# A change to a kernel

A Trainium2 kernel in raw Bass. Each change is traced through the code before it is run; then its result is given, and at the end why.

## The inputs

From the reference program:

~~~python
kernel_name = 'mk_conv_attn_hybrid_d2_conv_nhwc256_r4_ff904c'
~~~

The reference program's inputs, by name, type and shape:

~~~text
x: float32 [2, 16, 16, 64]
L0_conv_in_proj_w: float32 [64, 256]
L0_conv_conv_w: float32 [128, 128, 3, 3]
L0_conv_conv_b: float32 [128]
L0_conv_xproj_w: float32 [192, 128]
L0_conv_dt_w: float32 [4, 128, 16]
L0_conv_dt_b: float32 [4, 128]
L0_conv_A_logs: float32 [4, 128, 16]
L0_conv_Ds: float32 [4, 128]
L0_conv_out_proj_w: float32 [128, 64]
L1_attn_Wq: float32 [64, 64]
L1_attn_bq: float32 [64]
L1_attn_Wk: float32 [64, 64]
L1_attn_bk: float32 [64]
L1_attn_Wv: float32 [64, 64]
L1_attn_bv: float32 [64]
L1_ffn_router_w: float32 [8, 64]
L1_ffn_w1: float32 [8, 682, 64]
L1_ffn_w2: float32 [8, 64, 682]
L1_ffn_w3: float32 [8, 682, 64]
~~~

## The kernel

This version passes the check below. Parts that the changes do not touch are left out, as marked.

~~~python
import concourse.bass as bass
from concourse import mybir
from contextlib import ExitStack
FP32 = mybir.dt.float32
BF16 = mybir.dt.bfloat16
FP32R = mybir.dt.float32r
ALU = mybir.AluOpType
ACT = mybir.ActivationFunctionType
AX = mybir.AxisListType
B, H, W, C = 2, 16, 16, 64
L = H * W
T = B * L
P = 128
NT = T // P
D = 2 * C
N = 16
# ... lines 17 to 19 left out
E = 8
HID = 682
BODY = 4
LAG = 4
PAIRS = E // 2
STEPS = -(-2 * HID // P)
SHARED = HID // P
CUT = HID - SHARED * P
GROUPS = SHARED + 1
ORDER = [t for j in range(SHARED) for t in (j, SHARED + 1 + j)] + [SHARED]
TAPS = 9
WARM_UP = 10
# ... lines 32 to 37 stand in the diff
def hybrid_kernel(nc, x_grp, x_chan, x_tok, in_proj, conv_w, conv_b, xproj, dt_wb, a_logs, d_skip,
                  out_proj, w_qkv, w_router, w_up, w_down, out):
    ctx = ExitStack()
    with ctx:
        def sb(name, shape, dt=FP32):
            return ctx.enter_context(nc.sbuf_tensor(name, shape, dt))
        def sem(name):
            return ctx.enter_context(nc.semaphore(name))
        ps = ctx.enter_context(nc.psum_tensor("ps", [P, 8, 512], FP32))
        xg = sb("xg", [B * G, 2 * L])
        xc = sb("xc", [C, T])
        xt = sb("xt", [P, NT, C])
# ... lines 50 to 59 left out
        w_out = sb("w_out", [D, C])
        wqkv = sb("wqkv", [C + 1, 3, C])
        w_rt = sb("w_rt", [C, E])
# ... lines 63 to 65 left out
        ident = sb("ident", [P, P])
        flip = sb("flip", [D, D])
        sel_row = sb("sel_row", [3 * 2 * N, 2 * N], BF16)
        sel_grp = sb("sel_grp", [B * G, B, G, 2])
        band = sb("band", [P, 2, WIN])
        rank = sb("rank", [P, E])
        st_g = sb("st_g", [B * G, 6])
        mr_g = sb("mr_g", [B * G, 2])
        sd_g = sb("sd_g", [B * G, 1])
        mr_c = sb("mr_c", [C, B, 2])
        xn = sb("xn", [C, T])
        xpad = sb("xpad", [D, B, H + 2, W + 2])
        zs = sb("zs", [D, T])
        u = sb("u", [D, K, T])
        d_cross = sb("d_cross", [D, K // 2, D])
        dtr = sb("dtr", [2 * R + 1, K // 2, T])
        bc = sb("bc", [3 * 2 * N, 2, T], BF16)
        minus = sb("minus", [3 * 2 * N, 2 * 3 * 2 * N], BF16)
        ex = sb("ex", [D, K, T])
        rd = sb("rd", [D, 3, T])
        delta = sb("delta", [D, 2, T])
        du = sb("du", [D, 2, T])
        rings = sb("rings", [D, 4, BODY * T])
        da = rings[:, 0].rearrange("p (q b l) -> p q b l", q=BODY, b=B)
        hs, cs, hc = (rings[:, r].rearrange("p (q t) -> p q t", q=BODY) for r in (1, 2, 3))
        gated = rings[:].rearrange("p r (q t) -> p (r q) t", q=BODY)
        yg = sb("yg", [D, T])
        t1 = sb("t1", [P, NT, C])
        t2 = sb("t2", [P, NT, C])
        st = sb("st", [P, NT, 6])
        mv = sb("mv", [P, NT, 2])
        sd = sb("sd", [P, NT])
        rs = sb("rs", [P, NT])
        dm = sb("dm", [P, NT, C])
# ... lines 100 to 117 stand in the diff
        lo = sb("lo", [P, NT, E])
        le = sb("le", [P, NT, E])
        pb = sb("pb", [P, NT, E])
        g1 = sb("g1", [P, NT])
        g2 = sb("g2", [P, NT])
        g3 = sb("g3", [P, NT])
        m1 = sb("m1", [P, NT])
        m2 = sb("m2", [P, NT])
        key = sb("key", [P, NT, E])
        oh1 = sb("oh1", [P, NT, E])
        oh2 = sb("oh2", [P, NT, E])
        pb2 = sb("pb2", [P, NT, E])
        gate = sb("gate", [P, NT, E])
        si = sb("si", [P, 2, T])
        gl = sb("gl", [P, 4, T])
        ysb = sb("ysb", [P, T])
# ... lines 134 to 138 left out
        warm = gl[:, 0, 0:T // 2].bitcast(BF16)
        x_in, xc_in, xt_in, win_in, conv_in, prm_in, qkv_in, out_in = (
            sem(n) for n in ("x_in", "xc_in", "xt_in", "win_in", "conv_in", "prm_in", "qkv_in", "out_in"))
        raw_in = [sem(f"raw_in{i}") for i in range(2)]
        down_in = [sem(f"down_in{i}") for i in range(2)]
        slot_ready = [sem(f"slot_ready{i}") for i in range(2)]
        w_rounded, fT_kept = (sem(n) for n in ("w_rounded", "fT_kept"))
        stored = sem("stored")
        pool_step = sem("pool_step")
        dve_step = sem("dve_step")
        warm_set = sem("warm_set")
        dt_zero = sem("dt_zero")
        shared_zero = sem("shared_zero")
        pad_zero = sem("pad_zero")
        dtr_set = sem("dtr_set")
        rounding_ready = sem("rounding_ready")
        above_kept = sem("above_kept")
        da_zero = sem("da_zero")
        all_but_ln = sem("all_but_ln")
        sd_ready, mr_ready, mrc_ready, mrc_copied, xn_ready = (
            sem(n) for n in ("sd_ready", "mr_ready", "mrc_ready", "mrc_copied", "xn_ready"))
        flip_ready = sem("flip_ready")
        xi_ready, xi_padded, conv_ready, u_ready, z_done = (
            sem(n) for n in ("xi_ready", "xi_padded", "conv_ready", "u_ready", "z_done"))
        dtr_ready, dtr_kept, proj_ready, rest_ready, part_kept = (
            sem(n) for n in ("dtr_ready", "dtr_kept", "proj_ready", "rest_ready", "part_kept"))
        aexp_ready, aneg_ready, diag_ready = (sem(n) for n in ("aexp_ready", "aneg_ready", "diag_ready"))
        dt_ready, abs_ready, ex_ready, log_ready, delta_ready, du_ready = (
            sem(n) for n in ("dt_ready", "abs_ready", "ex_ready", "log_ready", "delta_ready", "du_ready"))
        b_ready, b_used, c_ready, c_kept, da_ready, scanned, weighted, summed = (
            sem(n) for n in ("b_ready", "b_used", "c_ready", "c_kept", "da_ready", "scanned",
                             "weighted", "summed"))
# ... lines 171 to 181 stand in the diff
        up_ready, silu_ready, glu_ready, down_done, y_kept, yT_ready, y_added, res_ready = (
            sem(n) for n in ("up_ready", "silu_ready", "glu_ready", "down_done", "y_kept", "yT_ready",
                             "y_added", "res_ready"))
        def tile_rows(s):
            return min(P, 2 * HID - ORDER[s] * P)
        def groups_through(S):
            return GROUPS * (S // STEPS) + S % STEPS // 2 + 1
# ... lines 189 to 209 left out
        BANK_B, BANK_XP, BANK_C, BANK_Y = 0, 2, 4, 6
# ... lines 211 to 213 left out
        BANK_WARM = 4
        PRM_IN = 16 * 7
        BANK_H, BANK_O = 0, 6
        @block.sync
        def _(sp):
# ... lines 219 to 231 left out
            sp.dma_start(xt[:], x_tok).then_inc(xt_in, 16)
            sp.dma_start(w_out[:], out_proj).then_inc(out_in, 16)
            sp.dma_start(wqkv[:], w_qkv).then_inc(qkv_in, 16)
            sp.dma_start(w_rt[:], w_router).then_inc(qkv_in, 16)
# ... lines 236 to 239 left out
            def load_down(pair):
                first, second, to = w_down[2 * pair], w_down[2 * pair + 1], wdn[:, pair % 2]
                own = P - CUT
                full = (HID - own) // P
                last = HID - own - full * P
                for dst, src in (
                        (to[:, 0:SHARED, :], first[0:SHARED * P].rearrange("(j p) c -> p j c", p=P)),
                        (to[0:CUT, SHARED, :], first[SHARED * P:HID]),
# ... lines 248 to 251 left out
                    sp.dma_start(dst, src).then_inc(down_in[pair % 2], 16)
# ... lines 253 to 266 left out
        def _(pool):
            done = [0]
            def step(ins):
                done[0] += 1
                ins.then_inc(pool_step, 1)
# ... lines 272 to 296 left out
            for k in range(K):
                half, odd = k // 2, k % 2
                for col, row in [(0, 2 * R + N * odd), (N, 2 * R + 2 * N + N * odd)]:
                    for copy in range(3):
                        at = col + 2 * N * copy
# ... lines 302 to 311 left out
            def rounding_of(k, part):
                rounding = rd[:, k % 3, :]
                if part == 0:
# ... lines 315 to 317 left out
                    nc.gpsimd.tensor_scalar(rounding, ex[:, k, :], 1.0, -1.0, ALU.add, ALU.add).then_inc(rounding_ready, 1)
                else:
                    pool.wait_ge(rounding_ready, 2 * k - 1)
                    nc.gpsimd.tensor_tensor(rounding, ex[:, k, :], rounding, ALU.subtract).then_inc(rounding_ready, 1)
            def prepare(k, part):
                rounding = rd[:, k % 3, :]
                if part == 0:
                    pool.wait_ge(rounding_ready, 2 * k)
                    pool.wait_ge(above_kept, k)
                    nc.gpsimd.tensor_tensor(rounding, above[k], rounding, ALU.add).then_inc(all_but_ln, 1)
                elif part == 1:
                    pool.wait_ge(all_but_ln, k)
                    pool.wait_ge(log_ready, k + 1)
                    nc.gpsimd.tensor_tensor(delta[:, k % 2, :], rounding, lg[k], ALU.add).then_inc(delta_ready, 1)
                elif part == 2:
                    pool.wait_ge(delta_ready, k + 1)
                    pool.wait_ge(u_ready, (3, 2, 4)[k - 1])
                    nc.gpsimd.tensor_tensor(du[:, k % 2, :], delta[:, k % 2, :], u[:, k, :], ALU.mult).then_inc(du_ready, 1)
            def low_piece(piece, n):
# ... lines 337 to 339 left out
                nc.gpsimd.tensor_tensor(wup[low], wraw[low], wup[low].bitcast(FP32), ALU.subtract).then_inc(slot_ready[0], 1)
                pool.wait_ge(slot_ready[0], piece + 1)
            def body(k, i):
                for q in range(BODY):
# ... lines 344 to 348 left out
                    nc.gpsimd.tensor_tensor(hc[:, q], hs[:, q], cs[:, q], ALU.mult).then_inc(weighted, 1)
# ... lines 350 to 395 left out
        def _(act):
            nc.scalar.preload_act_table_set("sqrt_and_others")
            act.wait_ge(dve_step, 3)
# ... lines 399 to 402 left out
            for b in range(B):
                last = nc.scalar.activation(xpad[:, b, 1:H + 1, 1:W + 1],
                                            ps[:, 0, b * L:(b + 1) * L].rearrange("p (h w) -> p h w", h=H), ACT.Copy)
                last.then_inc(xi_padded, 1)
# ... lines 407 to 410 left out
            nc.scalar.activation(u[:, 0, :], ps[:, 2, :], ACT.Silu, bias=b_conv[:]).then_inc(u_ready, 1)
            def by_columns(ap, inner):
                return ap.rearrange(f"p (b {inner}) -> p b w h", b=B, h=H, w=W)
            nc.scalar.activation(by_columns(u[:, 2, :], "w h"), by_columns(ps[:, 2, :], "h w"), ACT.Silu,
                                 bias=b_conv[:]).then_inc(u_ready, 1)
            def keep_dtr(half):
                act.wait_ge(dtr_ready, half + 1)
                nc.scalar.activation(dtr[0:2 * R, half, :], ps[0:2 * R, BANKS_DTR[half], :], ACT.Copy).then_inc(dtr_kept, 1)
            def keep_part(k, part):
# ... lines 420 to 423 left out
                nc.scalar.activation(bc[:, k % 2, :], ps[0:6 * N, BANK_XP, :], ACT.Copy).then_inc(part_kept, 1)
# ... lines 425 to 430 left out
            def exp_part(k):
                act.wait_ge(abs_ready, k + 1)
                nc.scalar.activation(ex[:, k, :], ex[:, k, :], ACT.Exp, scale=-1.0).then_inc(ex_ready, 1)
            def log_part(k):
                act.wait_ge(ex_ready, k + 1)
                nc.scalar.activation(lg[k], ex[:, k, :], ACT.Ln, bias=1.0).then_inc(log_ready, 1)
            def keep_flipped(k):
                act.wait_ge(flip_ready, (k + 1) // 2)
                nc.scalar.activation(u[:, k, :], ps[:, BANK_XP, :], ACT.Copy).then_inc(u_ready, 1)
            keep_dtr(0)
            nc.scalar.preload_act_table_set("exp_and_others")
            nc.scalar.activation(a_exp[:], a_log[:], ACT.Exp).then_inc(aexp_ready, 1)
            exp_part(0)
            exp_part(1)
            nc.scalar.preload_act_table_set("natural_log")
            log_part(0)
            log_part(1)
            nc.scalar.preload_act_table_set("exp_and_others")
            def body(k, i):
                if isinstance(i, int) and i == 0:
                    act.wait_ge(delta_ready, k + 1)
                for q in range(BODY):
# ... lines 453 to 455 left out
                    nc.scalar.activation(da[:, q, :, 1:L],
                                         delta[:, k % 2, :].rearrange("p (b l) -> p b l", b=B)[:, :, 1:L], ACT.Exp,
                                         scale=a_neg[:, bass.ds(k * N + col, 1)]).then_inc(da_ready, 1)
                    if k == 0 and n == 1:
                        keep_above(1)
                    if q % 2:
                        g = k * N // 2 + BODY // 2 * i + q // 2
                        two = slice(q - 1, q + 1)
                        act.wait_ge(c_ready, g + 1)
                        wait(act, weighted, k * N + BODY * i + q - BODY + 1)
                        nc.scalar.activation(cs[:, two], ps[:, BANK_C:BANK_C + 2, :], ACT.Copy).then_inc(c_kept, 1)
# ... lines 467 to 485 left out
                    elif k == 1:
                        if n == N + 6:
                            nc.scalar.preload_act_table_set("natural_log")
                            log_part(2)
                            log_part(3)
                            nc.scalar.preload_act_table_set("exp_and_others")
                        elif n in (N + 3, N + 10, N + 13):
                            keep_part(2, (N + 3, N + 10, N + 13).index(n))
                    elif k == 2:
                        if n == 2 * N + 2:
# ... lines 496 to 501 stand in the diff
                        nc.scalar.activation(wup[:, half // 2, half % 2], wraw[:, half // 2, half % 2],
                                             ACT.Copy).then_inc(w_rounded, 1)
            act.wait_ge(aneg_ready, 1)
            act.wait_ge(da_zero, 1)
            states_loop(nc.scalar, body, written_out=range(K))
            nc.scalar.preload_act_table_set("sqrt_and_others")
            act.wait_ge(var_ready, NT)
# ... lines 509 to 534 stand in the diff
                wait(act, yT_ready, pair)
                nc.scalar.activation(ysb[:], ps[:, BANK_O + pair % 2, :], ACT.Copy).then_inc(y_kept, 1)
            for pair in range(PAIRS):
                for s in range(STEPS):
                    S = STEPS * pair + s
                    rows = tile_rows(s)
                    act.wait_ge(up_ready, S + 1)
# ... lines 542 to 547 stand in the diff
        @block.vector
        def _(dve):
            done = [0]
            def chain(ins):
                done[0] += 1
                ins.then_inc(dve_step, 1)
                dve.wait_ge(dve_step, done[0])
            nc.vector.memset(gl[:, 0, 0:T // 2], 0.0).then_inc(warm_set, 1)
# ... lines 556 to 558 left out
            chain(nc.vector.bn_stats(st_g[:], xg[:]))
            chain(nc.vector.bn_aggr(mr_g[:], st_g[:]))
            chain(nc.vector.tensor_scalar(mr_g[:, 1:2], mr_g[:, 1:2], 1e-5, None, ALU.add))
            dve.wait_ge(sd_ready, 1)
            nc.vector.reciprocal(mr_g[:, 1:2], sd_g[:]).then_inc(mr_ready, 1)
            dve.wait_ge(mrc_ready, 1)
            nc.vector.tensor_copy(mr_c[:], ps[0:C, 7, 0:2 * B].rearrange("p (b s) -> p b s", b=B)).then_inc(mrc_copied, 1)
            dve.wait_ge(mrc_copied, 1)
            dve.wait_ge(xc_in, 16)
            for b in range(B):
                last = nc.vector.tensor_scalar(xn[:, b * L:(b + 1) * L], xc[:, b * L:(b + 1) * L], mr_c[:, b, 0:1],
                                               mr_c[:, b, 1:2], ALU.subtract, ALU.mult)
                last.then_inc(xn_ready, 1)
            nc.vector.memset(wdn[:, :, SHARED:SHARED + 2, :], 0.0).then_inc(shared_zero, 1)
# ... lines 573 to 578 stand in the diff
                chain(nc.vector.tensor_scalar(d_cross[:, half, :], ident[:], dsk[:, 2 * half:2 * half + 1], None, ALU.mult))
                nc.vector.scalar_tensor_tensor(d_cross[:, half, :], flip[:], dsk[:, 2 * half + 1:2 * half + 2],
                                               d_cross[:, half, :], ALU.mult, ALU.add).then_inc(diag_ready, 1)
            def step(ins):
                done[0] += 1
                ins.then_inc(dve_step, 1)
                return done[0]
            def body(k, i):
                if isinstance(i, int) and i == 0:
                    dve.wait_ge(du_ready, k + 1)
                def times_b(q):
                    n = k * N + BODY * i + q
                    dve.wait_ge(b_ready, n + 1)
                    nc.vector.tensor_tensor(driven(q), driven(q), du[:, k % 2, :], ALU.mult).then_inc(b_used, 1)
                def scan(q):
# ... lines 594 to 597 left out
                    nc.vector.tensor_tensor_scan(hs[:, q, :], da[:, q].rearrange("p b l -> p (b l)"),
                                                 driven(q), 0.0, ALU.mult, ALU.add).then_inc(scanned, 1)
# ... lines 600 to 619 left out
            nc.vector.tensor_scalar(a_neg[:], a_exp[:], -1.0, None, ALU.mult).then_inc(aneg_ready, 1)
# ... lines 621 to 623 left out
            chain(nc.vector.tensor_scalar(rounding, ex[:, 0, :], 1.0, -1.0, ALU.add, ALU.add))
            chain(nc.vector.tensor_tensor(rounding, ex[:, 0, :], rounding, ALU.subtract))
            mark = step(nc.vector.scalar_tensor_tensor(rounding, ps[:, BANKS_DT[0], :], 0.0, rounding, ALU.max, ALU.add))
            keep_first_part(2)
            dve.wait_ge(dve_step, mark)
            dve.wait_ge(log_ready, 1)
            nc.vector.tensor_tensor(delta[:, 0, :], rounding, lg[0], ALU.add).then_inc(delta_ready, 1)
            dve.wait_ge(delta_ready, 1)
            dve.wait_ge(u_ready, 1)
            nc.vector.tensor_tensor(du[:, 0, :], delta[:, 0, :], u[:, 0, :], ALU.mult).then_inc(du_ready, 1)
            states_loop(nc.vector, body)
            dve.wait_ge(y_ready, 1)
            dve.wait_ge(z_done, 1)
# ... lines 637 to 649 stand in the diff
                    aggregated.then_inc(var_ready, 1)
                dve.wait_ge(var_ready, NT * turn)
                chain(nc.vector.tensor_tensor(dm[:], src[:], over(mv[:, :, 0], C), ALU.subtract))
                dve.wait_ge(sdt_ready, turn)
                chain(nc.vector.reciprocal(rs[:], sd[:]))
                for b in range(B):
                    two = slice(2 * b, 2 * b + 2)
                    if turn == 1:
                        normed = nc.vector.tensor_tensor(tn[:, two], dm[:, two], rs[:, two].unsqueeze(2).broadcast_to([P, 2, C]),
                                                         ALU.mult)
                    else:
                        normed = nc.vector.tensor_tensor(
# ... lines 662 to 700 stand in the diff
                chain(nc.vector.tensor_reduce(g2[:], le[:], AX.X, ALU.add))
                chain(nc.vector.reciprocal(g3[:], g2[:]))
                chain(nc.vector.tensor_tensor(pb[:], le[:], over(g3[:], E), ALU.mult))
            def largest(src, top):
                chain(nc.vector.tensor_reduce(top[:], src[:], AX.X, ALU.max))
                chain(nc.vector.tensor_tensor(key[:], src[:], over(top[:], E), ALU.is_equal))
                chain(nc.vector.tensor_tensor(key[:], key[:], ranks, ALU.mult))
            def lowest_index(one_hot):
                chain(nc.vector.tensor_reduce(g1[:], key[:], AX.X, ALU.max))
                chain(nc.vector.tensor_tensor(one_hot[:], key[:], over(g1[:], E), ALU.is_equal))
            def renorm():
                chain(nc.vector.tensor_tensor(g2[:], m1[:], m2[:], ALU.add))
                chain(nc.vector.tensor_scalar(g2[:], g2[:], 1e-9, None, ALU.add))
                chain(nc.vector.reciprocal(g3[:], g2[:]))
            def gate_step(s):
# ... lines 716 to 719 left out
                elif s == 2:
                    lowest_index(oh1)
                    chain(nc.vector.scalar_tensor_tensor(pb2[:], oh1[:], -4.0, pb[:], ALU.mult, ALU.add))
                elif s == 3:
                    largest(pb2, m2)
                elif s == 4:
                    lowest_index(oh2)
                    chain(nc.vector.tensor_tensor(oh1[:], oh1[:], oh2[:], ALU.add))
                elif s == 5:
                    renorm()
                elif s == 6:
                    chain(nc.vector.tensor_tensor(pb[:], pb[:], over(g3[:], E), ALU.mult))
                    chain(nc.vector.tensor_tensor(gate[:], oh1[:], pb[:], ALU.mult))
            def add_pair(pair):
                dve.wait_ge(yT_ready, pair + 1)
                g_ap = gate[:, :, 2 * pair:2 * pair + 2].unsqueeze(3).broadcast_to([P, NT, 2, C])
                nc.vector.tensor_tensor(gy[:], ps[:, BANK_O + pair % 2, :].rearrange("p (t e c) -> p t e c", t=NT, e=2),
                                        g_ap, ALU.mult).then_inc(y_added, 1)
                dve.wait_ge(y_added, 2 * pair + 1)
                if pair < PAIRS - 1:
                    nc.vector.tensor_tensor(acc[:], acc[:], gy[:], ALU.add).then_inc(y_added, 1)
                    dve.wait_ge(y_added, 2 * pair + 2)
            def low_piece(piece):
                dve.wait_ge(w_rounded, rounds_through(1))
                low = (slice(C, 2 * C), 1, piece // 2, piece % 2)
                nc.vector.tensor_tensor(wup[low], wraw[low], wup[low].bitcast(FP32), ALU.subtract).then_inc(slot_ready[1], 1)
            dve.wait_ge(acc_set, 2)
            for pair in range(PAIRS):
                for s in range(STEPS):
                    S = STEPS * pair + s
                    rows = tile_rows(s)
                    dve.wait_ge(silu_ready, S + 1)
                    if S >= GATED:
# ... lines 753 to 758 stand in the diff
                        gate_step(s - 4)
                    elif s == 5:
                        add_pair(pair - 1)
            chain(nc.vector.tensor_tensor(t1[:], acc[:, :, 0, :], acc[:, :, 1, :], ALU.add))
            add_pair(PAIRS - 1)
            chain(nc.vector.tensor_tensor(t2[:], gy[:, :, 0, :], gy[:, :, 1, :], ALU.add))
            nc.vector.tensor_tensor(res[:], t1[:], t2[:], ALU.add).then_inc(res_ready, 1)
        @block.tensor
        def _(pe):
            def keep_warm(count, bank=BANK_WARM):
                for _ in range(count):
                    nc.tensor.matmul(ps[:, bank, :], warm[:, 0:P], warm[:], start=True, stop=True)
            pe.wait_ge(warm_set, 1)
            keep_warm(WARM_UP)
            pe.wait_ge(mr_ready, 1)
            pe.wait_ge(pool_step, 6)
            for b in range(B):
                last = nc.tensor.matmul(ps[0:C, 7, 2 * b:2 * b + 2], sel_grp[:, b].rearrange("p g c -> p (g c)"),
                                        mr_g[:], start=True, stop=True)
            last.then_inc(mrc_ready, 1)
            keep_warm(2)
            pe.wait_ge(xn_ready, B)
# ... lines 781 to 784 left out
            pe.wait_ge(xi_padded, B)
            pe.wait_ge(conv_in, 16)
            for tap in range(TAPS):
                last = nc.tensor.matmul(ps[:, 2, :], w_conv[:, tap, :],
                                        xpad[:, :, tap // 3:tap // 3 + H, tap % 3:tap % 3 + W],
                                        start=(tap == 0), stop=(tap == TAPS - 1))
            last.then_inc(conv_ready, 1)
# ... lines 792 to 794 left out
            def project(k):
                nc.tensor.matmul(ps[0:6 * N, BANK_XP if k else BANK_B, :], w_rep[:, k, :], u[:, 2 * (k // 2), :], start=True,
                                 stop=True).then_inc(proj_ready, 1)
            def take_off(k, part):
                pe.wait_ge(part_kept, 3 * k + part)
                nc.tensor.matmul(ps[0:6 * N, BANK_XP if k else BANK_B, :], minus[:, bass.ds(6 * N * part - 6 * N, 6 * N)],
                                 bc[:, k % 2, :], start=False, stop=True, skip_group_check=True).then_inc(rest_ready, 1)
# ... lines 802 to 806 left out
            def sum_state(q, n):
                wait(pe, weighted, n + 1)
                last_state = isinstance(n, int) and n == K * N - 1
                nc.tensor.matmul(ps[:, BANK_Y, :], ident[:], hc[:, q % BODY, :], start=False,
                                 stop=last_state).then_inc(y_ready if last_state else summed, 1)
            def body(k, i):
                peeled = i if isinstance(i, int) else None
                if peeled == 0:
                    pe.wait_ge(part_kept, 3 * (k + 1))
                for q in range(BODY):
                    n = k * N + BODY * i + q
                    if k == 0 and n == 2:
                        pe.wait_ge(delta_ready, 1)
                        keep_warm(5, BANKS_DT[0])
# ... lines 821 to 823 left out
                    nc.tensor.matmul(driven(q),
                                     sel_row[:, bass.ds(BODY * i + q, 1)].broadcast_to([6 * N, D]),
                                     bc[:, k % 2, :], start=True, stop=True).then_inc(b_ready, 1)
                    if q % 2 == 0:
                        wait(pe, c_kept, k * N // 2 + BODY // 2 * i + q // 2)
                        for p in (q, q + 1):
                            last = nc.tensor.matmul(ps[:, BANK_C + p % 2, :],
                                                    sel_row[:, bass.ds(N + BODY * i + p, 1)].broadcast_to([6 * N, D]),
                                                    bc[:, k % 2, :], start=True, stop=True)
                        last.then_inc(c_ready, 1)
# ... lines 834 to 847 left out
                            project(1)
                        elif n > 12 and n < 15:
                            take_off(1, n - 12)
                    elif k == 1:
                        if n == N + 2:
# ... lines 853 to 858 stand in the diff
                        elif n == 2 * N + 4:
                            pe.wait_ge(u_ready, K)
# ... lines 861 to 866 stand in the diff
            pe.wait_ge(prm_in, PRM_IN)
            dt_rows(0)
            pe.wait_ge(pool_step, 13 + 6 * K)
            project(0)
            pe.wait_ge(dtr_kept, 1)
# ... lines 872 to 880 left out
            pe.wait_ge(diag_ready, K // 2)
            skip(0)
            skip(1)
            states_loop(nc.tensor, body, written_out=range(K - 1))
            for n in range(K * N - LAG, K * N):
# ... lines 886 to 953 stand in the diff
                                                weights[:, at:at + rows], part[:],
                                                start=not rest, stop=rest)
                last.then_inc(up_ready, 1)
            def downs(pair, j):
                pe.wait_ge(glu_ready, STEPS * pair + min(2 * j + 2, STEPS))
                if j == 0:
                    pe.wait_ge(down_in[pair % 2], 16 * 5 * (pair // 2 + 1))
                    wait(pe, y_added, 2 * (pair - 2) + 1)
                    pe.wait_ge(lsub_ready, 1)
                for e in range(2):
# ... lines 964 to 966 left out
                    last = nc.tensor.matmul(ps[e * C:(e + 1) * C, BANK_O + pair % 2, :], wdn[0:rows, pair % 2, tile, :],
                                            gated[0:rows, (STEPS * pair + s) % GATED, :], start=(j == 0), stop=(j == GROUPS - 1))
                last.then_inc(down_done, 1)
            def turn_pair(pair):
                pe.wait_ge(y_kept, pair + 1)
                for t in range(NT):
                    last = nc.tensor.transpose(ps[:, BANK_O + pair % 2, t * P:(t + 1) * P], ysb[:, t * P:(t + 1) * P],
                                               ident[:])
                last.then_inc(yT_ready, 1)
            for pair in range(PAIRS):
# ... lines 977 to 982 stand in the diff
                    if pair == PAIRS - 1 and s == STEPS - 2:
                        for j in range(GROUPS - 2):
                            downs(pair, j)
                    if pair and s == 4:
                        turn_pair(pair - 1)
# ... lines 988 to 990 left out
def kernel(**inputs):
# ... lines 992 to 997 left out
    tok = x.reshape(T, C)
    cw = i["L0_conv_conv_w"]
    laid = {
        "x_grp": x.reshape(B, L, G, 2).transpose(0, 2, 3, 1).reshape(B * G, 2 * L),
        "x_chan": tok.T,
# ... lines 1003 to 1006 left out
        "xproj": i["L0_conv_xproj_w"].T.reshape(D, K // 2, 2 * R + 4 * N),
# ... lines 1008 to 1011 left out
        "w_qkv": _np.stack([_np.concatenate([i[f"L1_attn_W{n}"].T, i[f"L1_attn_b{n}"][None]], axis=0) for n in "qkv"], axis=1),
        "w_router": i["L1_ffn_router_w"].T,
# ... lines 1014 to 1018 left out
    for name, a in laid.items():
        a = _np.ascontiguousarray(a)
        arrays[f"{name}_dram"] = a
        args.append(nc.dram_tensor(f"{name}_dram", a.shape, _mybir.dt.from_np(a.dtype), kind="ExternalInput").ap())
# ... lines 1023 to 1025 left out
    return _np.asarray(r.results[0]["out_dram"]).transpose(1, 0, 2).reshape(B, H, W, C)
~~~

## The check

Each version is built for the chip and then run in the instruction-level simulator with its race detector on. The run must end, and the outputs must be finite and agree with the reference within bounds. A version can fail by a data race, a semaphore race, a deadlock, NaN or inf, wrong values, a read of memory that it has not written, or a refusal by the build. The simulator fills memory that was never written with NaN and refuses most reads of bytes that still belong to an earlier tile. The race detector takes semaphore waits and drains, with what follows from them, as order. Queue order serves between TensorE's matmuls and transposes, except in the row-tile case below; on another engine it does not order a compute instruction's write after an earlier compute instruction's read, whatever the distance. It also counts as data races, when nothing orders them, two engines on one PSUM bank and 32-partition quadrant, reads included; two matmuls from different row tiles of one tiling mode into one bank and quadrant; and two Pool instructions in which different Q7 cores both read or both write the same 16 partitions, the cores being counted from each operand's start partition. A wait on an engine's compute instruction covers its earlier compute instructions. Most reads of SBUF or PSUM bytes last written under another tensor's name are refused, padding included.

## Change 1, to the kernel above

~~~diff
--- before.py
+++ after.py
@@ -32,6 +32,7 @@
 GATED = 4 * BODY
 PIECE_AT = [48, 51, 54, 57]
 ROUND_AT = [40, 45, 49, 53]
+QK_AT = 3 * N
 REACH = 3
 WIN = P + 4
 NEG = -1.0e30
@@ -100,18 +101,15 @@
         tn = sb("tn", [P, NT, C])
         tn2 = sb("tn2", [P, NT, 2, C])
         tnT = sb("tnT", [C + 1, T])
-        qT = sb("qT", [C, T])
-        kT = sb("kT", [C, T])
-        v = sb("v", [P, NT, C])
-        sc = sb("sc", [P, NT, WIN])
-        mx = sb("mx", [P, NT])
+        wqkT = sb("wqkT", [C, 2, C + 1])
+        w_qk = sb("w_qk", [C + 1, C + 1])
+        qk = sb("qk", [C + 1, T])
+        v = sb("v", [P, NT, C + 1])
         eps = sb("eps", [P, 1])
         nm = sb("nm", [P, NT])
         pr = sb("pr", [P, NT, L])
-        sums = sb("sums", [P, NT])
         rsum = sb("rsum", [P, NT])
         prT = sb("prT", [P, NT, 2, P])
-        ov = sb("ov", [P, NT, C])
         fT = sb("fT", [C, T])
         fh = sb("fh", [P, T], FP32R)
         fl = sb("fl", [P, T], FP32R)
@@ -171,11 +169,13 @@
         y_ready, yg_ready, op_ready = (sem(n) for n in ("y_ready", "yg_ready", "op_ready"))
         var_ready, sdt_ready, tn_ready, tnT_ready, tnT_kept = (
             sem(n) for n in ("var_ready", "sdt_ready", "tn_ready", "tnT_ready", "tnT_kept"))
-        qk_ready, v_ready, q_kept, k_kept, v_kept, s_ready, mx_ready, pr_ready = (
-            sem(n) for n in ("qk_ready", "v_ready", "q_kept", "k_kept", "v_kept", "s_ready",
+        wqkT_ready, wqkT_kept, wqk_ready, wqk_kept, tnT_kept_a = (
+            sem(n) for n in ("wqkT_ready", "wqkT_kept", "wqk_ready", "wqk_kept", "tnT_kept_a"))
+        qk_ready, v_ready, qk_kept_d, qk_kept_a, v_ones, v_kept, s_ready, mx_ready, pr_ready = (
+            sem(n) for n in ("qk_ready", "v_ready", "qk_kept_d", "qk_kept_a", "v_ones", "v_kept", "s_ready",
                              "mx_ready", "pr_ready"))
-        prT_ready, prT_kept_a, prT_kept_d, o_ready = (
-            sem(n) for n in ("prT_ready", "prT_kept_a", "prT_kept_d", "o_ready"))
+        prT_ready, prT_kept_a, prT_kept_d, o_ready, fh_kept = (
+            sem(n) for n in ("prT_ready", "prT_kept_a", "prT_kept_d", "o_ready", "fh_kept"))
         fT_ready, lo_ready, lsub_ready, le_ready = (
             sem(n) for n in ("fT_ready", "lo_ready", "lsub_ready", "le_ready"))
         acc_set, f_split = sem("acc_set"), sem("f_split")
@@ -496,6 +496,14 @@
                             keep_flipped(3)
                         elif n in (2 * N + 6, 2 * N + 9, 2 * N + 12):
                             keep_part(3, (2 * N + 6, 2 * N + 9, 2 * N + 12).index(n))
+                    if n == QK_AT + 1:
+                        act.wait_ge(wqkT_ready, 2)
+                        nc.scalar.activation(wqkT[:].rearrange("d j c -> d (j c)"), ps[0:C, BANK_XP, 0:2 * (C + 1)],
+                                             ACT.Copy).then_inc(wqkT_kept, 1)
+                    elif n == QK_AT + 3:
+                        act.wait_ge(wqk_ready, 1)
+                        nc.scalar.activation(w_qk[:], ps[0:C + 1, BANK_XP, 2 * P:2 * P + C + 1], ACT.Copy,
+                                             scale=C ** -0.5).then_inc(wqk_kept, 1)
                     if n in ROUND_AT:
                         half = ROUND_AT.index(n)
                         act.wait_ge(raw_in[half // 2], 32)
@@ -509,26 +517,25 @@
             nc.scalar.activation(sd[:], mv[:, :, 1], ACT.Sqrt, bias=eps[:]).then_inc(sdt_ready, 1)
             nc.scalar.preload_act_table_set("exp_and_others")
             act.wait_ge(tnT_ready, 2)
-            nc.scalar.activation(tnT[0:C, L:T], ps[0:C, 3, 0:L], ACT.Copy).then_inc(tnT_kept, 1)
-            act.wait_ge(qk_ready, 1)
-            nc.scalar.activation(qT[:], ps[0:C, 0, :], ACT.Copy).then_inc(q_kept, 1)
-            act.wait_ge(v_ready, 1)
-            nc.scalar.activation(v[:], ps[:, 4, 0:NT * C].rearrange("p (t c) -> p t c", t=NT), ACT.Copy).then_inc(v_kept, 1)
+            nc.scalar.activation(tnT[0:C, L:T], ps[0:C, 3, 0:L], ACT.Copy).then_inc(tnT_kept_a, 1)
+            act.wait_ge(qk_ready, 2)
+            nc.scalar.activation(qk[:, L:T], ps[0:C + 1, 2, 0:L], ACT.Copy).then_inc(qk_kept_a, 1)
             for t in range(NT):
                 act.wait_ge(mx_ready, t // 2 + 1)
                 first = (t % 2) * (L - WIN)
-                nc.scalar.activation(pr[:, t, first:first + WIN], sc[:, t, :], ACT.Exp, bias=nm[:, t:t + 1], scale=C ** -0.5,
-                                     accum_out=sums[:, t:t + 1]).then_inc(pr_ready, 1)
-            act.wait_ge(prT_ready, 2)
-            nc.scalar.activation(prT[:, 2:4], ps[:, 1, :], ACT.Copy).then_inc(prT_kept_a, 1)
+                nc.scalar.activation(pr[:, t, first:first + WIN], ps[:, 5 + t // 2, (t % 2) * WIN:(t % 2 + 1) * WIN], ACT.Exp,
+                                     bias=nm[:, t:t + 1]).then_inc(pr_ready, 1)
+            act.wait_ge(prT_ready, NT)
+            nc.scalar.activation(prT[:, NT - 1], ps[:, NT - 1, 0:2 * P], ACT.Copy).then_inc(prT_kept_a, 1)
             nc.scalar.preload_act_table_set("sqrt_and_others")
             act.wait_ge(var_ready, 2 * NT)
             nc.scalar.activation(sd[:], mv[:, :, 1], ACT.Sqrt, bias=eps[:]).then_inc(sdt_ready, 1)
-            nc.scalar.preload_act_table_set("exp_and_others")
-            act.wait_ge(fT_ready, 1)
-            nc.scalar.activation(fT[:], ps[0:C, 2, :], ACT.Copy).then_inc(fT_kept, 1)
-            act.wait_ge(lsub_ready, 1)
-            nc.scalar.activation(le[:], lo[:], ACT.Exp).then_inc(le_ready, 1)
+            nc.scalar.preload_act_table_set("silu_and_others")
+            act.wait_ge(fT_ready, 2)
+            nc.scalar.activation(fh[:, L:T], ps[:, 7, 0:L], ACT.Copy).then_inc(fh_kept, 1)
+            for b in range(B):
+                act.wait_ge(f_split, 2 + b)
+                nc.scalar.activation(fT[:, b * L:(b + 1) * L], ps[0:C, 6 + b, 0:L], ACT.Copy).then_inc(fT_kept, 1)
             nc.scalar.preload_act_table_set("silu_and_others")
             def keep_pair(pair):
                 act.wait_ge(down_done, GROUPS * (pair + 1))
@@ -542,6 +549,11 @@
                     wait(act, glu_ready, S - 1)
                     nc.scalar.activation(si[0:rows, S % 2, :], ps[0:rows, BANK_H + 2 * (S % 3), :],
                                          ACT.Silu).then_inc(silu_ready, 1)
+                    if S == 2:
+                        nc.scalar.preload_act_table_set("exp_and_others")
+                        act.wait_ge(lsub_ready, 1)
+                        nc.scalar.activation(le[:], lo[:], ACT.Exp).then_inc(le_ready, 1)
+                        nc.scalar.preload_act_table_set("silu_and_others")
                     if pair and s == 3:
                         keep_pair(pair - 1)
             keep_pair(PAIRS - 1)
@@ -573,6 +585,7 @@
             nc.vector.memset(dtr[2 * R:2 * R + 1], 1.0).then_inc(dtr_set, 1)
             nc.vector.memset(da[:, :, :, 0:1], 0.0).then_inc(da_zero, 1)
             nc.vector.memset(tnT[C:C + 1, :], 1.0).then_inc(tnT_kept, 1)
+            nc.vector.memset(v[:, :, C:C + 1], 1.0).then_inc(v_ones, 1)
             dve.wait_ge(prm_in, PRM_IN)
             dve.wait_ge(pool_step, 8)
             for half in range(K // 2):
@@ -637,13 +650,12 @@
             for b in range(B):
                 one = slice(b * L, (b + 1) * L)
                 nc.vector.tensor_tensor(yg[:, one], ps[:, BANK_Y, one], zs[:, one], ALU.mult).then_inc(yg_ready, 1)
-            dve.wait_ge(op_ready, 1)
             dve.wait_ge(xt_in, 16)
             def over(ap, n):
-                return ap.unsqueeze(2).broadcast_to([P, NT, n])
-            def layer_norm(src, turn):
-                for t in range(NT):
-                    last = step(nc.vector.bn_stats(st[:, t, :], src[:, t, :]))
+                return ap.unsqueeze(2).broadcast_to([P, ap.shape[1], n])
+            def statistics(src, t):
+                return step(nc.vector.bn_stats(st[:, t, :], src[:, t, :]))
+            def layer_norm(src, turn, last):
                 dve.wait_ge(dve_step, last)
                 for t in range(NT):
                     aggregated = nc.vector.bn_aggr(mv[:, t, :], st[:, t, :])
@@ -662,39 +674,52 @@
                             tn2[:, two], dm[:, two].unsqueeze(2).broadcast_to([P, 2, 2, C]),
                             rs[:, two].unsqueeze(2).unsqueeze(3).broadcast_to([P, 2, 2, C]), ALU.mult)
                     normed.then_inc(tn_ready, 1)
-            chain(nc.vector.tensor_tensor(t1[:], xt[:], ps[:, 0, 0:NT * C].rearrange("p (t c) -> p t c", t=NT), ALU.add))
-            layer_norm(t1, 1)
+            for b in range(B):
+                two = slice(2 * b, 2 * b + 2)
+                dve.wait_ge(op_ready, b + 1)
+                chain(nc.vector.tensor_tensor(t1[:, two], xt[:, two], ps[:, b, 0:2 * C].rearrange("p (t c) -> p t c", t=2), ALU.add))
+                for t in (2 * b, 2 * b + 1):
+                    last = statistics(t1, t)
+            layer_norm(t1, 1, last)
             dve.wait_ge(tnT_ready, 1)
             nc.vector.tensor_copy(tnT[0:C, 0:L], ps[0:C, 1, 0:L]).then_inc(tnT_kept, 1)
-            dve.wait_ge(qk_ready, 2)
-            for b in range(B):
-                nc.vector.tensor_copy(kT[:, b * L:(b + 1) * L], ps[0:C, 2, b * L:(b + 1) * L]).then_inc(k_kept, 1)
+            dve.wait_ge(qk_ready, 1)
+            nc.vector.tensor_copy(qk[:, 0:L], ps[0:C + 1, 0, 0:L]).then_inc(qk_kept_d, 1)
+            for b in range(B):
+                dve.wait_ge(s_ready, b + 1)
+                nc.vector.tensor_reduce(nm[:, 2 * b:2 * b + 2], ps[:, 5 + b, 0:2 * WIN].rearrange("p (t l) -> p t l", t=2),
+                                        AX.X, ALU.max, negate=True).then_inc(mx_ready, 1)
+            dve.wait_ge(v_ready, 1)
+            dve.wait_ge(v_ones, 1)
+            nc.vector.tensor_copy(v[:, :, 0:C], ps[:, 4, 0:NT * C].rearrange("p (t c) -> p t c", t=NT)).then_inc(v_kept, 1)
+            for t in range(NT - 1):
+                dve.wait_ge(prT_ready, t + 1)
+                nc.vector.tensor_copy(prT[:, t], ps[:, t, 0:2 * P].rearrange("p (k q) -> p k q", k=2)).then_inc(prT_kept_d, 1)
             for b in range(B):
                 two = slice(2 * b, 2 * b + 2)
-                dve.wait_ge(s_ready, b + 1)
-                chain(nc.vector.tensor_tensor(sc[:, two, :],
-                                              ps[:, 5 + b, 0:2 * WIN].rearrange("p (t l) -> p t l", t=2), band[:], ALU.add))
-                chain(nc.vector.tensor_reduce(mx[:, two], sc[:, two, :], AX.X, ALU.max))
-                nc.vector.tensor_scalar(nm[:, two], mx[:, two], -(C ** -0.5), None, ALU.mult).then_inc(mx_ready, 1)
-            dve.wait_ge(prT_ready, 1)
-            nc.vector.tensor_copy(prT[:, 0:2], ps[:, 0, :].rearrange("p (t k q) -> p t k q", t=2, k=2)).then_inc(prT_kept_d, 1)
-            dve.wait_ge(pr_ready, NT)
-            chain(nc.vector.reciprocal(rsum[:], sums[:]))
-            dve.wait_ge(o_ready, 1)
-            chain(nc.vector.tensor_tensor(ov[:], ps[:, 7, 0:NT * C].rearrange("p (t c) -> p t c", t=NT), over(rsum[:], C), ALU.mult))
-            chain(nc.vector.tensor_tensor(t2[:], t1[:], ov[:], ALU.add))
-            layer_norm(t2, 2)
+                o_b = ps[:, (4, 7)[b], 0:2 * (C + 1)].rearrange("p (t c) -> p t c", t=2)
+                dve.wait_ge(o_ready, b + 1)
+                chain(nc.vector.reciprocal(rsum[:, two], o_b[:, :, C]))
+                for t in (2 * b, 2 * b + 1):
+                    normed = step(nc.vector.scalar_tensor_tensor(t2[:, t], o_b[:, t % 2, 0:C], rsum[:, t:t + 1], t1[:, t],
+                                                                 ALU.mult, ALU.add))
+                dve.wait_ge(dve_step, normed)
+                for t in (2 * b, 2 * b + 1):
+                    last = statistics(t2, t)
+            layer_norm(t2, 2, last)
+            dve.wait_ge(fT_ready, 1)
+            nc.vector.tensor_copy(fh[:, 0:L], ps[:, 6, 0:L]).then_inc(f_split, 1)
+            dve.wait_ge(f_split, 1)
+            nc.vector.tensor_tensor(fl[:, 0:L], ps[:, 6, 0:L], fh[:, 0:L].bitcast(FP32), ALU.subtract).then_inc(f_split, 1)
+            dve.wait_ge(fh_kept, 1)
+            nc.vector.tensor_tensor(fl[:, L:T], ps[:, 7, 0:L], fh[:, L:T].bitcast(FP32), ALU.subtract).then_inc(f_split, 1)
             nc.vector.tensor_copy(acc[:, :, 0, :], t2[:]).then_inc(acc_set, 1)
             nc.vector.memset(acc[:, :, 1, :], 0.0).then_inc(acc_set, 1)
-            dve.wait_ge(fT_ready, 1)
-            dve.wait_ge(fT_kept, 1)
-            nc.vector.tensor_copy(fh[:], ps[:, 2, :]).then_inc(f_split, 1)
-            dve.wait_ge(f_split, 1)
-            nc.vector.tensor_tensor(fl[:], ps[:, 2, :], fh[:].bitcast(FP32), ALU.subtract).then_inc(f_split, 1)
-            dve.wait_ge(lo_ready, NT)
-            lps = ps[:, 7, 0:NT * E].rearrange("p (t e) -> p t e", t=NT)
-            chain(nc.vector.tensor_reduce(g1[:], lps, AX.X, ALU.max))
-            nc.vector.tensor_tensor(lo[:], lps, over(g1[:], E), ALU.subtract).then_inc(lsub_ready, 1)
+            def router_max():
+                lps = ps[:, 7, 0:NT * E].rearrange("p (t e) -> p t e", t=NT)
+                dve.wait_ge(lo_ready, NT)
+                chain(nc.vector.tensor_reduce(g1[:], lps, AX.X, ALU.max))
+                nc.vector.tensor_tensor(lo[:], lps, over(g1[:], E), ALU.subtract).then_inc(lsub_ready, 1)
             ranks = rank[:].unsqueeze(1).broadcast_to([P, NT, E])
             def softmax():
                 dve.wait_ge(le_ready, 1)
@@ -753,6 +778,8 @@
                         dve.wait_ge(down_done, groups_through(S - GATED))
                     nc.vector.tensor_tensor(gated[0:rows, S % GATED, :], ps[0:rows, BANK_H + 2 * (S % 3) + 1, :],
                                             si[0:rows, S % 2, :], ALU.mult).then_inc(glu_ready, 1)
+                    if S == 1:
+                        router_max()
                     if pair == 0 and s < 4:
                         low_piece(s)
                     elif pair == 0:
@@ -853,6 +880,11 @@
                             project(2)
                         elif n in (N + 5, N + 11):
                             take_off(2, (N + 5, N + 11).index(n) + 1)
+                    elif k == 3:
+                        if peeled == 0 and q == 0:
+                            transpose_qk()
+                        elif peeled == 0 and q == 2:
+                            merge_qk()
                     elif k == 2:
                         if n == 2 * N + 1:
                             flip_channels(1)
@@ -861,6 +893,15 @@
                             project(3)
                         elif n in (2 * N + 7, 2 * N + 10):
                             take_off(3, (2 * N + 7, 2 * N + 10).index(n) + 1)
+            def transpose_qk():
+                pe.wait_ge(qkv_in, 32)
+                for j in range(2):
+                    nc.tensor.transpose(ps[0:C, BANK_XP, j * (C + 1):(j + 1) * (C + 1)], wqkv[:, j, :],
+                                        ident[0:C + 1, 0:C + 1]).then_inc(wqkT_ready, 1)
+            def merge_qk():
+                pe.wait_ge(wqkT_kept, 1)
+                nc.tensor.matmul(ps[0:C + 1, BANK_XP, 2 * P:2 * P + C + 1], wqkT[:, 0, :], wqkT[:, 1, :], start=True,
+                                 stop=True).then_inc(wqk_ready, 1)
             def flip_channels(half):
                 nc.tensor.matmul(ps[:, BANK_XP, :], flip[:], u[:, 2 * half, :], start=True, stop=True).then_inc(flip_ready, 1)
             pe.wait_ge(u_ready, 1)
@@ -886,68 +927,80 @@
                 sum_state(n, n)
             keep_warm(3)
             pe.wait_ge(out_in, 16)
-            for t in range(NT):
-                pe.wait_ge(yg_ready, t // 2 + 1)
-                last = nc.tensor.matmul(ps[:, 0, t * C:(t + 1) * C], yg[:, t * P:(t + 1) * P], w_out[:], start=True, stop=True)
-            last.then_inc(op_ready, 1)
-            keep_warm(12)
+            for b in range(B):
+                pe.wait_ge(yg_ready, b + 1)
+                for t in (2 * b, 2 * b + 1):
+                    last = nc.tensor.matmul(ps[:, b, (t % 2) * C:(t % 2 + 1) * C], yg[:, t * P:(t + 1) * P], w_out[:], start=True,
+                                            stop=True)
+                last.then_inc(op_ready, 1)
+            for b in range(B):
+                nc.tensor.matmul(ps[:, 5 + b, 0:2 * WIN], ident[:], band[:].rearrange("p t l -> p (t l)"), start=True,
+                                 stop=True)
+            keep_warm(8)
             for t in range(NT):
                 pe.wait_ge(tn_ready, t // 2 + 1)
                 last = nc.tensor.matmul(ps[0:C, 1 + 2 * (t // 2), (t % 2) * P:(t % 2 + 1) * P], tn[:, t, :], ident[:],
                                         start=True, stop=True)
                 if t % 2:
                     last.then_inc(tnT_ready, 1)
-            keep_warm(2)
-            pe.wait_ge(tnT_kept, 3)
-            pe.wait_ge(qkv_in, 32)
-            for j in range(2):
-                nc.tensor.matmul(ps[0:C, 2 * j, :], wqkv[:, j, :], tnT[:], start=True, stop=True).then_inc(qk_ready, 1)
+            keep_warm(1)
+            pe.wait_ge(wqk_kept, 1)
+            for b in range(B):
+                if b == 0:
+                    pe.wait_ge(tnT_kept, 2)
+                else:
+                    pe.wait_ge(tnT_kept_a, 1)
+                nc.tensor.matmul(ps[0:C + 1, 2 * b, 0:L], w_qk[:], tnT[:, b * L:(b + 1) * L], start=True, stop=True).then_inc(qk_ready, 1)
+            for b in range(B):
+                if b == 0:
+                    pe.wait_ge(qk_kept_d, 1)
+                else:
+                    pe.wait_ge(qk_kept_a, 1)
+                for t in (2 * b, 2 * b + 1):
+                    last = nc.tensor.matmul(ps[:, 5 + b, (t % 2) * WIN:(t % 2 + 1) * WIN], qk[:, t * P:(t + 1) * P],
+                                            tnT[:, b * L + (t % 2) * (L - WIN):b * L + (t % 2) * (L - WIN) + WIN],
+                                            start=False, stop=True, skip_group_check=True)
+                last.then_inc(s_ready, 1)
             for t in range(NT):
                 last = nc.tensor.matmul(ps[:, 4, t * C:(t + 1) * C], tnT[:, t * P:(t + 1) * P], wqkv[:, 2, :], start=True, stop=True)
             last.then_inc(v_ready, 1)
-            pe.wait_ge(q_kept, 1)
-            for b in range(B):
-                pe.wait_ge(k_kept, b + 1)
-                for t in (2 * b, 2 * b + 1):
-                    last = nc.tensor.matmul(ps[:, 5 + b, (t % 2) * WIN:(t % 2 + 1) * WIN], qT[:, t * P:(t + 1) * P],
-                                            kT[:, b * L + (t % 2) * (L - WIN):b * L + (t % 2) * (L - WIN) + WIN], start=True, stop=True)
-                last.then_inc(s_ready, 1)
-            pe.wait_ge(v_kept, 1)
-            keep_warm(8)
             for t in range(NT):
                 pe.wait_ge(pr_ready, t + 1)
                 for kt in range(2):
-                    at = ((t % 2) * 2 + kt) * P
-                    last = nc.tensor.transpose(ps[:, t // 2, at:at + P], pr[:, t, kt * P:(kt + 1) * P], ident[:])
-                if t % 2:
-                    last.then_inc(prT_ready, 1)
+                    last = nc.tensor.transpose(ps[:, t, kt * P:(kt + 1) * P], pr[:, t, kt * P:(kt + 1) * P], ident[:])
+                last.then_inc(prT_ready, 1)
+            pe.wait_ge(v_kept, 1)
             for t in range(NT):
-                if t < 2:
-                    pe.wait_ge(prT_kept_d, 1)
+                if t < NT - 1:
+                    pe.wait_ge(prT_kept_d, t + 1)
                 else:
                     pe.wait_ge(prT_kept_a, 1)
                 for kt in range(2):
-                    last = nc.tensor.matmul(ps[:, 7, t * C:(t + 1) * C], prT[:, t, kt, :], v[:, 2 * (t // 2) + kt, :],
-                                            start=(kt == 0), stop=(kt == 1))
-            last.then_inc(o_ready, 1)
-            keep_warm(16)
+                    last = nc.tensor.matmul(ps[:, (4, 7)[t // 2], (t % 2) * (C + 1):(t % 2 + 1) * (C + 1)], prT[:, t, kt, :],
+                                            v[:, 2 * (t // 2) + kt, :], start=(kt == 0), stop=(kt == 1))
+                if t % 2:
+                    last.then_inc(o_ready, 1)
+            keep_warm(12, 0)
             for t in range(NT):
                 pe.wait_ge(tn_ready, B + t // 2 + 1)
-                last = nc.tensor.transpose(ps[:, 2, t * P:(t + 1) * P],
+                last = nc.tensor.transpose(ps[:, 6 + t // 2, (t % 2) * P:(t % 2 + 1) * P],
                                            tn2[:, t].rearrange("p a c -> p (a c)"), ident[:])
-            last.then_inc(fT_ready, 1)
-            keep_warm(4)
-            pe.wait_ge(fT_kept, 1)
-            for t in range(NT):
-                nc.tensor.matmul(ps[:, 7, t * E:(t + 1) * E], fT[0:C, t * P:(t + 1) * P], w_rt[:], start=True,
-                                 stop=True).then_inc(lo_ready, 1)
+                if t % 2:
+                    last.then_inc(fT_ready, 1)
+            def router():
+                pe.wait_ge(fT_kept, B)
+                pe.wait_ge(f_split, 3)
+                for t in range(NT):
+                    nc.tensor.matmul(ps[:, 7, t * E:(t + 1) * E], fT[0:C, t * P:(t + 1) * P], w_rt[:], start=True,
+                                     stop=True).then_inc(lo_ready, 1)
             def ups(pair, s):
                 S = STEPS * pair + s
                 rows, at = tile_rows(s), ORDER[s] * P
                 wait(pe, glu_ready, S - 2)
                 for part, rest in ((fh, False), (fl, True)):
                     if S == 0:
-                        pe.wait_ge(f_split, 1 + rest)
+                        pe.wait_ge(fh_kept, 1)
+                        pe.wait_ge(f_split, 1 + 2 * rest)
                     for which in range(2):
                         weights = wup[:, pair % 2, which].rearrange("p e h -> p (e h)")
                         last = nc.tensor.matmul(ps[0:rows, BANK_H + 2 * (S % 3) + which, :],
@@ -977,6 +1030,8 @@
                 pe.wait_ge(slot_ready[pair % 2], splits_through(pair))
                 for s in range(STEPS):
                     ups(pair, s)
+                    if pair == 0 and s == 1:
+                        router()
                     if pair and s == 1:
                         for j in range(GROUPS):
                             downs(pair - 1, j)
~~~

### Trace

1. Hunks in order.
 - Constant `QK_AT = 3 * N` = 48.
 - Buffers: `qT, kT, sc, mx, sums, ov` go; `wqkT, w_qk, qk` arrive; `v` is 65 wide.
 - Semaphores: `wqkT_*`, `wqk_*`, `tnT_kept_a`, `qk_kept_d/a`, `v_ones`, `fh_kept`.
 - ACT body: two copies out of bank 2, at n=49 and n=51.
 - ACT tail: new tnT/qk copies, Exp straight from banks 5/6, prT tile 3 from bank 3, `fh` half and two `fT` halves from banks 6/7, router Exp moved to S=2.
 - DVE: ones memset, per-batch residual and statistics, negated max, prT 0..2, fused normalise, `fh/fl` split, `router_max` at S=1.
 - PE: `transpose_qk`, `merge_qk`, out projection in banks 0/1, band preload, scores with `start=False`, o in banks 4/7, tn2 transposes in 6/7, router after ups(0,1).

2. Space. Removed per partition: qT 2048, kT 2048, sc 2112, ov 1024, mx and sums 16 each. Added: wqkT 520, w_qk 260, qk 2048, v +16. Usage falls.

3. Is the merged weight algebra right? `transpose` of `wqkv[:, j, :]` [65,64] with `ident[0:C + 1, 0:C + 1]` gives [64,65] at columns 65j. `merge_qk` gives wqkT0.T @ wqkT1 = Wq Wk^T, [65,65]. ACT scales by C^-0.5. The next matmul, lhsT=`w_qk`, rhs=`tnT`, gives qk[b,i] = sum_a M[a,b] tn[a,i]; the scores then contract b with `tnT`. That is tn_i M tn_j, biases included through the ones row. The scale is applied once, since Exp now has none. The values agree.

4. Does bank 2 conflict during the states loop? At k=3, i=0 the PE has done `pe.wait_ge(part_kept, 3 * (k + 1))` = 12, so ACT's last `keep_part(3, ..)` read of BANK_XP has completed before the transposes. `merge_qk` writes bank 2 only after `wqkT_kept` 1. The later `ps[0:C + 1, 2 * b, 0:L]` with b=1 follows `wqk_kept` 1. Input weights are covered by `qkv_in` 32, which is two DMAs at 16 each. `states_loop` and `driven` are left out. The DVE body's own `isinstance(i, int) and i == 0` wait indicates that i=0 is peeled there too.

5. Can n=49 and n=50 lock each other? PE q=0 issues driven(48), c for 48/49, then the transposes. ACT n=49 needs c_ready 25 and weighted 46, makes c_kept 25, then waits wqkT_ready 2, already issued. PE q=2 needs c_kept 25, issues c 50/51, then waits wqkT_kept, which ACT supplies at n=49. ACT n=51 needs c_ready 26, issued before the merge, then wqk_ready. No cycle. n=49 also lies in ROUND_AT, but that is a separate `if`, so both run.

6. Out projection. b=0 writes bank 0 after yg_ready 1, which covers DVE's earlier scans; b=1 writes bank 1 after yg_ready 2. DVE adds bank 0 after op_ready 1 while PE is in bank 1: different banks. `last = statistics(t1, t)` ends as the newest step number, and `layer_norm` waits for it. Chain before each statistics pair orders the t1 read. In turn 2 `st` is overwritten after `var_ready` NT has been waited, so bn_aggr's reads are over.

7. Do the band values survive until the scores? The band matmul writes columns 0..263 of banks 5 and 6 with start=True, so per the Trainium skill's PSUM page the bits there are set in all four quadrants. Afterwards keep_warm uses bank 4, tn transposes banks 1/3, qk banks 0/2: none clears 5 or 6. Scores with `start=False` at 0..131 and 132..263 therefore add. Bank 6 was read by DVE for `yg`, closed by yg_ready 2. Bank 5 was read by ACT for `cs`; PE's own wait on the last `weighted` orders it through Pool's product. `band` was written by Pool, and that same wait on a later Pool instruction covers it. NEG is finite, and zero times it stays zero.

8. Softmax. `negate=True` gives -max per row; ACT's Exp with this bias reads bank 5 after mx_ready 1, bank 6 after mx_ready 2. DVE reads bank 6 while ACT reads bank 5, which is allowed. The row sum is now column 64 of the o product: v's column is set by the memset and the copy waits `v_ones`. The sum runs over 256 entries of pr instead of 132. The entries outside the window already had to be zero, since the old product with `v` read all 256.

9. tnT: memset (1) and the DVE copy (2) both increment `tnT_kept`; PE b=0 waits 2. ACT's half uses its own semaphore. qk halves likewise: DVE columns 0:L, ACT L:T, each waited before its scores. No two engines share one of these counters.

10. prT. PE writes bank t. Bank 0 was read by DVE (qk_kept_d), bank 1 by the tnT copy (tnT_kept 2), bank 2 by ACT (qk_kept_a), bank 3 by ACT (tnT_kept_a); all are waited. Trips: t=0 waits prT_kept_d 1, t=2 waits 3, t=3 waits prT_kept_a 1. o for b=0 overwrites bank 4 after v_kept. DVE then reads bank 4 while PE is in bank 7, and keep_warm moves to bank 0, whose reader is finished.

11. Fused normalise. `scalar_tensor_tensor` has one PSUM tensor input (`o_b`), with t1 and rsum in SBUF: legal. rsum is chained, and `normed` is waited before statistics. For WAR on `dm` and `rs` against turn 1, s_ready 2 follows PE's tn_ready 2, so both readers are finished.

12. Split. Bank 6: last ACT Exp covered by pr_ready 4. Bank 7: DVE's o reads precede tn_ready of turn 2. DVE fh (f_split 1), fl (2), then after fh_kept the second fl (3). ACT reads bank 7 for fh after fT_ready 2, bank 6 for fT after f_split 2, bank 7 after f_split 3. No two readers overlap in a bank. ups(0,0) waits fh_kept, f_split 1, then 3.

13. Router. It runs after ups S=1 in bank 7, after fT_kept 2 and f_split 3. DVE at S=1 waits lo_ready 4; ACT at S=2 waits lsub_ready, which needs silu 2, already done. PE ups(2) waits glu_ready 0 and ups(3) glu_ready 1, neither behind ACT's Exp. ups banks are 0..5; bank 7 is next written by downs(1), after lsub_ready. `softmax` at S=4 waits le_ready. The Silu table is reloaded after the Exp; the doubled preload earlier only costs time.

14. Weighing. No fault is found on the printed lines. The riskiest new access is the accumulation of scores onto the band in banks 5/6. It is closed by the `start=True` band matmul with no later start there, and by the `yg_ready` wait at b+1 = 2 before it. Residual risk lies in the omitted `states_loop`, and in rounding moving a router choice. The forecast is a pass.

Verdict before the run: it passes the check (chance of passing: 89 in 100).

### Result

The version passed the check. It also gave the right result on a Trainium2 chip.

## Why change 1 passed

A near version failed with a data race:

~~~text
PsumBankConflict: PSUM bank conflict (core 0): DVE READ(ps) and the earlier PE WRITE(ps) both use PSUM bank 4, partitions 0-31, and nothing orders them: the earlier instruction is PE instruction #306 and engine DVE is only synchronized with PE instructions through #291.
Prior Instruction I-2235 :  PE Matmult out=[dt.float32@ps_set+2048:[[4096, 128], [1, 512]]] in=[dt.bfloat16@gl_set:[[4096, 128], [1, 512]], dt.bfloat16@gl_set:[[4096, 128], [1, 128]]] start_tensor_calc=True stop_tensor_calc=True tile_size=(128, 128) tile_position=(0, 0) 
[cut]
~~~

From that version to this one:

~~~diff
--- before.py
+++ after.py
@@ -981,5 +981,5 @@
                 if t % 2:
                     last.then_inc(o_ready, 1)
-            keep_warm(12)
+            keep_warm(12, 0)
             for t in range(NT):
                 pe.wait_ge(tn_ready, B + t // 2 + 1)
~~~

The easiest place to break is bank 4. With this change the first batch's output product lands there: `(4, 7)[t // 2]`. DVE reads it through `o_b` after `o_ready` 1, first in `reciprocal`, then in two `scalar_tensor_tensor` instructions. PE meanwhile goes on to the second batch in bank 7 and then to warm-up matmuls. The only wait on DVE in between is `prT_kept_d` 3 at t=2, and DVE raises that before it reads `o_b`, so it does not cover those reads. `keep_warm` defaults to `BANK_WARM = 4`, so `keep_warm(12, 0)` is what keeps PE out of the bank being read. Bank 0 is free: its last reader, the `prT` copy for t=0, is covered by `prT_kept_d` 1, which PE waited for earlier.

The near version had `keep_warm(12)`. Its message shows a PE matmul at offset 2048 fp32, which is 4 × 512, hence bank 4, fed by `gl_set` in bf16, which is `warm`. DVE was synchronized only through PE #291, likely the matmul that raised `o_ready` to 1, while the writer was #306. The rule comes from the message and the PSUM page: two engines on one bank and quadrant need an order.

In the kernel before the change, `o` was in bank 7 and bank 4's last reader, ACT's `v` copy, was covered by `v_kept`. The near version on a chip: not run.

The trace in hindsight. The forecast was right. Step 10 decided it: "keep_warm moves to bank 0, whose reader is finished" is the very line that separates this version from the near one, and it also states that DVE reads bank 4 while PE is in bank 7. Step 14 ranked the band accumulation in banks 5 and 6 as riskiest; the near version broke in bank 4 instead. Step 4 leaned on the left-out `states_loop` and on the omitted waits of `keep_part`. The pass in the simulator and the right result on the chip settle those doubts, and the one about rounding moving a router choice, for the inputs run.

To carry over. When a change moves a live result into the PSUM bank that warm-up matmuls use by default, check every later warm-up call against the reader of that bank, since a wait for the producer does not hold back the matmuls issued after it.
